# Zero-fill of the first-rows table spread over node finding and the adjacency build, with the build's window stores deferred by one pair

A Trainium2 kernel in raw Bass, reviewed for correctness before it was run.

## The reference

~~~python
import numpy as np
import jax
import jax.numpy as jnp
def _softmax(x, axis=-1):
    return jax.nn.softmax(x, axis=axis)
def _gelu(x):
    return jax.nn.gelu(x, approximate=True)
def _silu(x):
    return jax.nn.silu(x)
def _sigmoid(x):
    return jax.nn.sigmoid(x)
def _layernorm(x, axis=-1, eps=1e-05):
    m = jnp.mean(x, axis=axis, keepdims=True)
    v = jnp.var(x, axis=axis, keepdims=True)
    return (x - m) / jnp.sqrt(v + eps)
def _scatter_add(tgt, idx, src, axis=0):
    return tgt.at[idx].add(src)
def _segment_sum(src, seg, n):
    return jax.ops.segment_sum(src, seg, n)
kernel_name = 'mk_gnn_resnorm_d2_gnn_r8_96c75d'
def setup_inputs(seed: int=0):
    np.random.seed(seed)
    _w = jnp.asarray
    def _rec_inputs():
        import jax
        import jax.numpy as jnp
        _gk = jax.random.key(seed)
        x = -0.0005121 + 1.001 * jax.random.normal(jax.random.fold_in(_gk, 1), (12500, 64), jnp.float32)
        _s = jax.random.randint(jax.random.fold_in(_gk, 2), (200000,), 0, 12500, jnp.int32)
        _d = jax.random.randint(jax.random.fold_in(_gk, 3), (200000,), 0, 12500, jnp.int32)
        _loop = jnp.arange(12500, dtype=jnp.int32)
        src = jnp.concatenate([_s, _d, _loop])
        dst = jnp.concatenate([_d, _s, _loop])
        _o = jnp.argsort(dst, stable=True)
        src = src[_o]
        dst = dst[_o]
        edge_attr_2 = 0.000452788 + 0.999756 * jax.random.normal(jax.random.fold_in(_gk, 11), (412500, 2), jnp.float32)
        edge_attr_64 = -9.77346e-05 + 0.999888 * jax.random.normal(jax.random.fold_in(_gk, 12), (412500, 64), jnp.float32)
        return (x, src, dst, edge_attr_2, edge_attr_64)
    x, src, dst, edge_attr_2, edge_attr_64 = _rec_inputs()
    def _L0_gnn_setup():
        import jax, jax.numpy as jnp
        import numpy as np
        NUM_LAYERS = 3
        def _lightgcn_layer(x, src, dst, num_nodes):
            msgs = x[src]
            summed = jax.ops.segment_sum(msgs, dst, num_segments=num_nodes)
            counts = jax.ops.segment_sum(jnp.ones((src.shape[0],), x.dtype), dst, num_segments=num_nodes)
            denom = jnp.maximum(counts, 1.0)
            return summed / denom[:, None]
        key = jax.random.key(seed)
        k1, k2, k3 = jax.random.split(key, 3)
        N, D, E = (6250, 64, 100000)
        x = jax.random.normal(k1, (N, D), dtype=jnp.float32)
        src = jax.random.randint(k2, (E,), 0, N)
        dst = jax.random.randint(k3, (E,), 0, N)
        edge_index = jnp.stack([src, dst], axis=0).astype(jnp.int64)
        return {'x': x, 'edge_index': edge_index}
    _L0_gnn_all = _L0_gnn_setup()
    _L0_gnn_in = {k: v for k, v in _L0_gnn_all.items() if k in ()}
    del _L0_gnn_all
    def _L1_gnn_setup():
        import jax, jax.numpy as jnp
        import numpy as np
        N = 6250
        E = 100000
        C = 64
        SPACEDIM = 2
        LN_EPS = 1e-05
        def _mlp(x, Wh, bh, Wo, bo, ln_w, ln_b):
            for i in range(Wh.shape[0]):
                x = jax.nn.relu(x @ Wh[i] + bh[i])
            x = x @ Wo + bo
            mu = jnp.mean(x, axis=-1, keepdims=True)
            var = jnp.var(x, axis=-1, keepdims=True)
            return (x - mu) * jax.lax.rsqrt(var + LN_EPS) * ln_w + ln_b
        key = jax.random.key(seed)
        ks = jax.random.split(key, 16)
        s = 1.0 / np.sqrt(C)
        inp = {'x': jax.random.normal(ks[0], (N, C), jnp.float32), 'e': jax.random.normal(ks[1], (E, C), jnp.float32), 'nvec': jax.random.normal(ks[2], (E, SPACEDIM), jnp.float32), 'edge_index': jax.random.randint(ks[3], (2, E), 0, N, jnp.int64), 'flux_Wh': jax.random.normal(ks[4], (3, C, C), jnp.float32) * s, 'flux_bh': jax.random.normal(ks[5], (3, C), jnp.float32) * s, 'flux_Wo': jax.random.normal(ks[6], (C, C * SPACEDIM), jnp.float32) * s, 'flux_bo': jax.random.normal(ks[7], (C * SPACEDIM,), jnp.float32) * s, 'flux_ln_w': jnp.ones((C * SPACEDIM,), jnp.float32), 'flux_ln_b': jnp.zeros((C * SPACEDIM,), jnp.float32), 'a_Wh': jax.random.normal(ks[8], (3, C, C), jnp.float32) * s, 'a_bh': jax.random.normal(ks[9], (3, C), jnp.float32) * s, 'a_Wo': jax.random.normal(ks[10], (C, C), jnp.float32) * s, 'a_bo': jax.random.normal(ks[11], (C,), jnp.float32) * s, 'a_ln_w': jnp.ones((C,), jnp.float32), 'a_ln_b': jnp.zeros((C,), jnp.float32)}
        return inp
    _L1_gnn_all = _L1_gnn_setup()
    _L1_gnn_in = {k: v for k, v in _L1_gnn_all.items() if k in ('flux_Wh', 'flux_bh', 'flux_Wo', 'flux_bo', 'flux_ln_w', 'flux_ln_b', 'a_Wh', 'a_bh', 'a_Wo', 'a_bo', 'a_ln_w', 'a_ln_b')}
    del _L1_gnn_all
    return {'x': x, 'src': src, 'dst': dst, 'edge_attr_2': edge_attr_2, 'edge_attr_64': edge_attr_64, 'L1_gnn_flux_Wh': _L1_gnn_in['flux_Wh'], 'L1_gnn_flux_bh': _L1_gnn_in['flux_bh'], 'L1_gnn_flux_Wo': _L1_gnn_in['flux_Wo'], 'L1_gnn_flux_bo': _L1_gnn_in['flux_bo'], 'L1_gnn_flux_ln_w': _L1_gnn_in['flux_ln_w'], 'L1_gnn_flux_ln_b': _L1_gnn_in['flux_ln_b'], 'L1_gnn_a_Wh': _L1_gnn_in['a_Wh'], 'L1_gnn_a_bh': _L1_gnn_in['a_bh'], 'L1_gnn_a_Wo': _L1_gnn_in['a_Wo'], 'L1_gnn_a_bo': _L1_gnn_in['a_bo'], 'L1_gnn_a_ln_w': _L1_gnn_in['a_ln_w'], 'L1_gnn_a_ln_b': _L1_gnn_in['a_ln_b']}
def reference(x, src, dst, edge_attr_2, edge_attr_64, L1_gnn_flux_Wh, L1_gnn_flux_bh, L1_gnn_flux_Wo, L1_gnn_flux_bo, L1_gnn_flux_ln_w, L1_gnn_flux_ln_b, L1_gnn_a_Wh, L1_gnn_a_bh, L1_gnn_a_Wo, L1_gnn_a_bo, L1_gnn_a_ln_w, L1_gnn_a_ln_b):
    import jax
    import jax.numpy as jnp
    def _L0_gnn_ref(x, edge_index):
        import jax, jax.numpy as jnp
        import numpy as np
        NUM_LAYERS = 3
        def _lightgcn_layer(x, src, dst, num_nodes):
            msgs = x[src]
            summed = jax.ops.segment_sum(msgs, dst, num_segments=num_nodes)
            counts = jax.ops.segment_sum(jnp.ones((src.shape[0],), x.dtype), dst, num_segments=num_nodes)
            denom = jnp.maximum(counts, 1.0)
            return summed / denom[:, None]
        src = edge_index[0]
        dst = edge_index[1]
        n = x.shape[0]
        for _ in range(NUM_LAYERS):
            x = _lightgcn_layer(x, src, dst, n)
        return x
    def _L1_gnn_ref(x, e, nvec, edge_index, flux_Wh, flux_bh, flux_Wo, flux_bo, flux_ln_w, flux_ln_b, a_Wh, a_bh, a_Wo, a_bo, a_ln_w, a_ln_b):
        import jax, jax.numpy as jnp
        import numpy as np
        N = 6250
        E = 100000
        C = 64
        SPACEDIM = 2
        LN_EPS = 1e-05
        def _mlp(x, Wh, bh, Wo, bo, ln_w, ln_b):
            for i in range(Wh.shape[0]):
                x = jax.nn.relu(x @ Wh[i] + bh[i])
            x = x @ Wo + bo
            mu = jnp.mean(x, axis=-1, keepdims=True)
            var = jnp.var(x, axis=-1, keepdims=True)
            return (x - mu) * jax.lax.rsqrt(var + LN_EPS) * ln_w + ln_b
        src = edge_index[0]
        dst = edge_index[1]
        x_send = x[src]
        x_recv = x[dst]
        n_e = x_send.shape[0]
        c = x.shape[1]
        fs = _mlp(x_send, flux_Wh, flux_bh, flux_Wo, flux_bo, flux_ln_w, flux_ln_b)
        fr = _mlp(x_recv, flux_Wh, flux_bh, flux_Wo, flux_bo, flux_ln_w, flux_ln_b)
        flux_send = jnp.einsum('ecd,ed->ec', fs.reshape(n_e, c, SPACEDIM), nvec)
        flux_recv = jnp.einsum('ecd,ed->ec', fr.reshape(n_e, c, SPACEDIM), nvec)
        a_ws = _mlp((x_send + x_recv) * 0.5, a_Wh, a_bh, a_Wo, a_bo, a_ln_w, a_ln_b)
        flux = 0.5 * (flux_send + flux_recv) - 0.5 * a_ws * (x_send - x_recv)
        agg = jax.ops.segment_sum(flux, dst, num_segments=x.shape[0])
        return x + agg
    edge_index = jnp.stack([src, dst])
    x = _layernorm(x + _L0_gnn_ref(x, edge_index), axis=-1)
    x = _layernorm(x + _L1_gnn_ref(x, edge_attr_64, edge_attr_2, edge_index, L1_gnn_flux_Wh, L1_gnn_flux_bh, L1_gnn_flux_Wo, L1_gnn_flux_bo, L1_gnn_flux_ln_w, L1_gnn_flux_ln_b, L1_gnn_a_Wh, L1_gnn_a_bh, L1_gnn_a_Wo, L1_gnn_a_bo, L1_gnn_a_ln_w, L1_gnn_a_ln_b), axis=-1)
    return x
_drawn_inputs = setup_inputs
def setup_inputs(seed=0):
    import zlib
    import numpy as np
    out = dict(_drawn_inputs(seed))
    spreads = {'L1_gnn_flux_ln_w': (1.0, 0.2),
     'L1_gnn_flux_ln_b': (0.0, 0.1),
     'L1_gnn_a_ln_w': (1.0, 0.2),
     'L1_gnn_a_ln_b': (0.0, 0.1)}
    factors = {}
    for name, (base, spread) in spreads.items():
        noise = np.random.default_rng([zlib.crc32(name.encode()), seed]).standard_normal(out[name].shape)
        drawn = base * np.exp(spread * noise) if base else spread * noise
        out[name] = jnp.asarray(drawn.astype(out[name].dtype))
    for name, factor in factors.items():
        out[name] = (out[name] * factor).astype(out[name].dtype)
    return out
~~~

## The kernel before

This version passed the check below.

Parts that the change does not touch are left out, as marked.

~~~python
from contextlib import ExitStack, contextmanager
import concourse.bass as bass
import concourse.mybir as mybir
F32 = mybir.dt.float32
BF16 = mybir.dt.bfloat16
I32 = mybir.dt.int32
ALU = mybir.AluOpType
ACT = mybir.ActivationFunctionType
AX = mybir.AxisListType.X
P = 128
N = 12500
E = 412500
C = 64
K = 16
NB = 4
CH = -(-E // (P * K))
T = CH * K
EP = P * T
J = -(-N // P)
NP = P * J
U8 = mybir.dt.uint8
FP8 = mybir.dt.float8e4
SLOTS = 64
BLK = 32
NBLK = T // BLK
NEAR = 7
MANY = 4
PAIRS = J // 2
GN = 8
STEPS = P // GN
VALS = P + J
AROW = J * P
E_LAST = E - (P - 1) * T
N_LAST = N - (J - 1) * P
W4 = 2 * C + 2
ROW = 5 * C
JG = 14
NG = J // JG
GP = 8
PADP = max(p for p in range(1, P + 1) if 2 * (EP - E) % p == 0)
EPS = 1e-5
PAD_DST = 128 * P - 1
assert J % JG == 0 and CH > NB and P == 128 and J < P and T % BLK == 0 and 2 * SLOTS == P and JG % 2 == 0
CLEARS = 64
Z = T * C // CLEARS
class Chunk:
    def __init__(self, r, place, ring=NB):
        self.r, self.place, self.ring = r, place, ring
# ... lines 49 to 51 left out
        self.turn2 = r * (ring // 2) + place // 2
    def before(self):
        return Chunk(self.r, self.place - 1, self.ring)
def chunks(eng, body, total=CH, ring=NB):
    peel = ring + (total - ring) % ring
    for c in range(peel):
        body(Chunk(0, c, ring))
    with eng.Fori(0, (total - peel) // ring) as r:
        for j in range(ring):
            body(Chunk(r, peel + j, ring))
def early(h, n):
    return isinstance(h.c, int) and h.c < n
@contextmanager
def semaphores(nc):
    held = []
    def sem(name):
        held.append(nc.alloc_semaphore(name))
# ... lines 69 to 81 left out
def build_program(nc, x, src, dst, nvec, fWh, fbh, fWo, fbo, flw, flb, aWh, abh, aWo, abo, alw, alb, out):
    scratch = lambda name, shape, dt=F32: nc.dram_tensor(name, shape, dt).ap()
    X = scratch("x_layer", (NP, C))
    X1 = scratch("x_mid", (NP, C))
    S = scratch("running", (EP, C))
    S4 = scratch("running_flux", (EP, W4))
    B = scratch("first_rows", (EP + NP, C))
    T4 = scratch("table", (NP, ROW))
    NV = scratch("nvec_padded", (EP, 2))
    A = scratch("adjacency", (J * P, AROW), U8)
    FIRST = scratch("block_firsts", (P, NBLK))
    DST = scratch("dst_padded", (EP,))
    SRC2 = scratch("src_split", (EP, 2), BF16)
    SLOT = scratch("slots", (P, PAIRS * 2 * P), BF16)
    top = ExitStack()
    with top:
        sb = lambda name, shape, dt=F32: top.enter_context(nc.sbuf_tensor(name, shape, dt))
        src_sb = sb("src_sb", [P, T], I32)
        keep = sb("keep", [P, T])
        ident = sb("ident", [P, P])
        eps_col = sb("eps_col", [P, 1])
        end_idx = sb("end_idx", [P, J], I32)
        start_idx = sb("start_idx", [P, J], I32)
        has = sb("has", [P, J])
        cnt = sb("cnt", [P, J])
        rcnt = sb("rcnt", [P, J])
        beyond = sb("beyond", [P, 1], I32)
        first_dst = sb("first_dst", [P, 1], I32)
        lead_idx = sb("lead_idx", [P, 1], I32)
        goes_on = sb("goes_on", [P, P])
        passes = sb("passes", [P, P])
        ends_here = sb("ends_here", [P, P])
        run_end = sb("run_end", [P, W4])
        carried = sb("carried", [P, W4])
        ones = sb("ones", [P, P])
        b_zero = nc.alloc_semaphore("b_zero")
        with ExitStack() as ctx:
            sb = lambda name, shape, dt=F32: ctx.enter_context(nc.sbuf_tensor(name, shape, dt))
            src_f = sb("src_f", [P, NEAR + T])
            first_row = sb("first_row", [P, 2 * P])
            zeros = sb("zeros", [P, Z])
            prepare(nc, src, dst, nvec, NV, B, b_zero, FIRST, DST, SRC2, src_sb, src_f, keep, ident, eps_col, first_dst,
                    lead_idx, goes_on, passes, ends_here, ones, first_row, zeros)
            find_nodes(nc, b_zero, FIRST, DST, SRC2, SLOT, src_f, first_row, ident, ones, cnt, has, rcnt, end_idx,
                       start_idx, beyond)
        nc.clear_and_free_semaphores([b_zero])
        nc.all_engine_barrier()
        build_matrix(nc, SLOT, A)
        general = nc.values_load(beyond[0:1, 0:1], min_val=0, max_val=2 * P)
        with nc.If(general == 0):
            nc.all_engine_barrier()
            dense_layers(nc, A, x, X, rcnt)
            nc.all_engine_barrier()
        with nc.Else():
            nc.all_engine_barrier()
            for layer, table in ((1, x), (2, X), (3, X)):
                gcn_pass(nc, f"l{layer}", table, src_sb, keep, S, run_end)
                node_sums(nc, f"n{layer}", S, X, run_end, carried, ident, goes_on, passes, ends_here,
                          lead_idx, end_idx, rcnt)
            nc.all_engine_barrier()
        node_mlps(nc, x, X, X1, T4, B, start_idx, eps_col, ident, fWh, fbh, fWo, fbo, flw, flb,
                  aWh, alw, alb)
        flux_pass(nc, T4, B, NV, S4, src_sb, keep, first_dst, run_end, ident, eps_col,
                  aWh, abh, aWo, abo)
        final(nc, S4, T4, X1, out, run_end, carried, ident, goes_on, passes, ends_here, lead_idx,
              end_idx, has, cnt, eps_col, alw, alb)
def prepare(nc, src, dst, nvec, NV, B, b_zero, FIRST, DST, SRC2, src_sb, src_f, keep, ident, eps_col, first_dst,
            lead_idx, goes_on, passes, ends_here, ones, first_row, zeros):
    with semaphores(nc) as sem_, ExitStack() as ctx:
        sem = lambda name: sem_(f"prep_{name}")
        sb = lambda name, shape, dt=F32: ctx.enter_context(nc.sbuf_tensor(f"prep_{name}", shape, dt))
        wide_src = sb("wide_src", [P, NEAR + T], I32)
        dst_i = sb("dst_i", [P, T], I32)
        dst_f, col = sb("dst_f", [P, T]), sb("col", [P, T])
        low = sb("low", [P, T], I32)
        firsts = sb("firsts", [P, NBLK])
        split = sb("split", [P, T, 2], BF16)
        part_row = sb("part_row", [P, 1])
        lead = sb("lead", [P, 1])
        diag = sb("diag", [P, 2 * P])
        one_part = sb("one_part", [P, P])
        rows_ps = ctx.enter_context(nc.psum_tensor("rows_ps", [P, 2 * P], F32))
# ... lines 164 to 167 left out
        mid = slice(NEAR, NEAR + T)
        block = ctx.enter_context(nc.Block())
        @block.sync
        def _(sp):
            sp.wait_ge(cleared, 2)
            for own, e in ((dst_i[:, :], dst), (wide_src[:, mid], src)):
                sp.dma_start(own[0:P - 1, :], e[0:(P - 1) * T].rearrange("(p t) -> p t", p=P - 1)).then_inc(loaded, 16)
                sp.dma_start(own[P - 1:P, 0:E_LAST], e[(P - 1) * T:E].rearrange("(p t) -> p t", p=1)).then_inc(loaded, 16)
            sp.dma_start(wide_src[1:P, 0:NEAR], src[0:(P - 1) * T].rearrange("(p t) -> p t", p=P - 1)[:, T - NEAR:T]).then_inc(loaded, 16)
            sp.wait_ge(tables, 1)
            sp.dma_start(DST.rearrange("(p t) -> p t", p=P), dst_f[:, :]).then_inc(written, 16)
            sp.wait_ge(tables, 2)
            sp.dma_start(FIRST, firsts[:, :]).then_inc(written, 16)
            sp.wait_ge(tables, 4)
            sp.dma_start(SRC2.rearrange("(p t) c -> p (t c)", p=P), split[:, :, :].rearrange("p t c -> p (t c)")).then_inc(written, 16)
            sp.wait_ge(written, 48)
        @block.scalar
        def _(act):
            act.dma_start(NV[0:E, :], nvec[:, :]).then_inc(nv_done, 16)
            act.wait_ge(zeroed, 1)
            act.dma_start(NV[E:EP, :].rearrange("t c -> (t c)").rearrange("(p t) -> p t", p=PADP),
                          zeros[0:PADP, 0:2 * (EP - E) // PADP]).then_inc(nv_done, 16)
            act.wait_ge(nv_done, 32)
            Bv = B[0:EP, :].rearrange("(p t) c -> p (t c)", p=P)
            for z in range(CLEARS):
                act.dma_start(Bv[:, z * Z:(z + 1) * Z], zeros[:, :]).then_inc(b_zero, 16)
        @block.gpsimd
        def _(pool):
            o = Chain(pool, pool_order)
            pool.memset(zeros[:, :], 0.0).then_inc(zeroed, 1)
            o.link(pool.memset(ident[:, :], 0.0))
            pool.memset(ones[:, :], 1.0).then_inc(consts, 1)
            pool.affine_select(out=ident[:, :], in_=ident[:, :], compare_op=ALU.not_equal, fill=1.0,
                               base=0, pattern=[[-1, P]], channel_multiplier=1).then_inc(consts, 1)
            pool.iota(part_row[:, :], pattern=[[1, 1]], base=0, channel_multiplier=T,
                      allow_small_or_imprecise_dtypes=True).then_inc(consts, 1)
            pool.iota(col[:, :], pattern=[[1, T]], base=0, channel_multiplier=0,
                      allow_small_or_imprecise_dtypes=True).then_inc(consts, 1)
        @block.tensor
        def _(pe):
            pe.wait_ge(consts, 4)
            pe.wait_ge(diag_ready, 2)
            pe.matmul(rows_ps[:, :], ones[:, :], diag[:, :], start=True, stop=True).then_inc(rows_seen, 1)
        @block.vector
        def _(dve):
            o = Chain(dve, order)
            dve.memset(dst_i[:, :], PAD_DST).then_inc(cleared, 1)
            dve.memset(wide_src[:, :], 0).then_inc(cleared, 1)
            dve.memset(eps_col[:, :], EPS)
            dve.memset(keep[:, 0:1], 0.0)
            dve.memset(goes_on[:, 0:1], 0.0)
            dve.memset(passes[:, 0:1], 0.0)
# ... lines 220 to 224 left out
            dve.wait_ge(consts, 4)
            dve.tensor_scalar(diag[:, 0:P], ident[:, :], dst_f[:, 0:1], None, ALU.mult).then_inc(diag_ready, 1)
            dve.tensor_scalar(diag[:, P:2 * P], ident[:, :], dst_f[:, T - 1:T], None, ALU.mult).then_inc(diag_ready, 1)
            o.link(dve.tensor_scalar(low[:, :], wide_src[:, mid], P - 1, None, ALU.bitwise_and))
            dve.tensor_copy(split[:, :, 0], low[:, :]).then_inc(tables, 1)
            dve.wait_ge(tables, 3)
            o.link(dve.tensor_scalar(low[:, :], wide_src[:, mid], 7, None, ALU.logical_shift_right))
            dve.tensor_copy(split[:, :, 1], low[:, :]).then_inc(tables, 1)
            dve.tensor_copy(src_sb[:, :], wide_src[:, mid])
            dve.tensor_tensor(keep[:, 1:T], dst_f[:, 1:T], dst_f[:, 0:T - 1], ALU.is_equal)
            dve.tensor_copy(first_dst[:, :], dst_i[:, 0:1])
            o.link(dve.tensor_copy(src_f[:, :], wide_src[:, :]))
            o.link(dve.scalar_tensor_tensor(col[:, :], dst_f[:, :], float(NP), col[:, :], ALU.is_ge, ALU.mult))
            o.link(dve.tensor_tensor(src_f[:, mid], src_f[:, mid], col[:, :], ALU.add))
            o.link(dve.tensor_scalar(col[:, :], dst_f[:, :], dst_f[:, 0:1], None, ALU.is_equal))
            o.link(dve.tensor_reduce(lead[:, :], col[:, :], AX, ALU.add))
            o.link(dve.tensor_scalar(lead[:, :], lead[:, :], part_row[:, 0:1], -1.0, ALU.add, ALU.add))
            dve.tensor_copy(lead_idx[:, :], lead[:, :])
            dve.wait_ge(rows_seen, 1)
            o.link(dve.tensor_copy(first_row[:, :], rows_ps[:, :]))
            fr, lr = first_row[:, 0:P], first_row[:, P:2 * P]
            o.link(dve.tensor_tensor(one_part[:, :], fr, lr, ALU.is_equal))
            o.link(dve.tensor_tensor(goes_on[:, 1:P], fr[:, 1:P], lr[:, 0:P - 1], ALU.is_equal))
            o.link(dve.tensor_tensor(passes[:, 1:P], goes_on[:, 1:P], one_part[:, 0:P - 1], ALU.mult))
            o.link(dve.tensor_scalar(ends_here[:, 0:P - 1], passes[:, 1:P], -1.0, 1.0, ALU.mult, ALU.add))
def find_nodes(nc, b_zero, FIRST, DST, SRC2, SLOT, src_f, first_row, ident, ones, cnt, has, rcnt, end_idx,
               start_idx, beyond):
    with semaphores(nc) as sem_, ExitStack() as ctx:
        sem = lambda name: sem_(f"find_{name}")
        sb = lambda name, shape, dt=F32: ctx.enter_context(nc.sbuf_tensor(f"find_{name}", shape, dt))
        node_id, start, at = sb("node_id", [P, J]), sb("start", [P, J + 1]), sb("at", [P, J])
        slot_id = sb("slot_id", [P, SLOTS])
        idx = [sb(f"idx{i}", [P, J], I32) for i in range(3)]
        less = sb("less", [P, JG, P])
        less2 = sb("less2", [P, JG, P])
        firsts, near = sb("firsts", [P, J, NBLK]), sb("near", [P, J, BLK])
        picked = sb("picked", [P, J, SLOTS, 2], BF16)
        mask = sb("mask", [P, JG, SLOTS], BF16)
        down, wrap = sb("down", [P, P]), sb("wrap", [P, P])
        ident_bf = sb("ident_bf", [P, P], BF16)
        turned_sb = sb("turned_sb", [P, PAIRS, 2, P], BF16)
        same, same_sum = sb("same", [P, T], BF16), sb("same_sum", [P, T], BF16)
        hits, most, t, u, end = sb("hits", [P, NBLK]), sb("most", [P, 1]), sb("t", [P, J]), sb("u", [P, J]), sb("end", [P, J])
        big = sb("big", [P, 1])
        end_ps, any_ps = (ctx.enter_context(nc.psum_tensor(n, [P, J], F32)) for n in ("end_ps", "any_ps"))
        turned_ps = [ctx.enter_context(nc.psum_tensor(f"turned_ps{i}", [P, 2, P], F32)) for i in range(2)]
# ... lines 271 to 274 left out
        fetched = [[sem(f"fetched{i}_{g}") for g in range(NG)] for i in range(3)]
        block = ctx.enter_context(nc.Block())
        @block.gpsimd
        def _(pool):
# ... lines 279 to 287 left out
            pool.memset(wrap[0:1, P - 1:P], 1.0).then_inc(consts, 1)
            views = (FIRST, DST.rearrange("(e o) -> e o", o=1), SRC2)
            for i, (table, rows) in enumerate(zip(views, (firsts, near, picked))):
                for g in range(NG):
                    pool.wait_ge(found[i], g + 1)
                    for j in range(g * JG, (g + 1) * JG):
                        into = rows[:, j, :] if i < 2 else rows[:, j, :, :].rearrange("p s c -> p (s c)")
                        pool.indirect_dma_start(into, None, table,
                                                bass.IndirectOffsetOnAxis(ap=idx[i][:, j:j + 1], axis=0))\
                            .then_inc(fetched[i][g], 16)
        @block.tensor
        def _(pe):
# ... lines 300 to 303 left out
            pe.wait_ge(asked, 1)
            pe.matmul(any_ps[:, 0:1], ones[:, :], big[:, :], start=True, stop=True).then_inc(told, 1)
            for q in range(PAIRS):
                pe.wait_ge(masked, 2 * q // JG + 1)
                if q >= 2:
                    pe.wait_ge(taken, q - 1)
                for i in range(2):
                    mm = pe.matmul(turned_ps[q % 2][:, i, :], picked[:, 2 * q:2 * q + 2, :, i].rearrange("p j s -> p (j s)"),
                                   ident_bf[:, :], start=True, stop=True)
                mm.then_inc(turned, 1)
        @block.scalar
        def _(act):
            for q in range(PAIRS):
                act.wait_ge(turned, q + 1)
                act.activation(turned_sb[:, q, :, :], turned_ps[q % 2][:, :, :], ACT.Copy).then_inc(taken, 1)
        @block.sync
        def _(sp):
            sp.wait_ge(taken, PAIRS)
            sp.dma_start(SLOT, turned_sb[:, :, :, :].rearrange("p q i n -> p (q i n)")).then_inc(slots_out, 16)
            sp.wait_ge(slots_out, 16)
            sp.wait_ge(b_zero, 16 * CLEARS)
        @block.vector
        def _(dve):
            o = Chain(dve, order)
            dve.wait_ge(consts, 4)
            o.link(dve.tensor_copy(ident_bf[:, :], ident[:, :]))
            o.link(dve.memset(start[:, J:J + 1], float(E)))
            for i in range(3):
                for g in range(NG):
                    js = slice(g * JG, (g + 1) * JG)
                    if i:
                        dve.wait_ge(fetched[i - 1][g], 16 * JG)
                    n = (P, NBLK, BLK)[i]
                    keys = (first_row[:, 0:P].unsqueeze(1).broadcast_to([P, JG, P]), firsts[:, js, :], near[:, js, :])[i]
                    buf = (less if g % 2 else less2)[:, :, 0:n]
                    o.link(dve.tensor_tensor(buf, keys, node_id[:, js].unsqueeze(2).broadcast_to([P, JG, n]), ALU.is_lt))
# ... lines 340 to 352 left out
            for d in range(1, NEAR + 1):
                into = same_sum if d == 1 else same
                o.link(dve.tensor_tensor(into[:, :], src_f[:, NEAR:NEAR + T], src_f[:, NEAR - d:NEAR - d + T], ALU.is_equal))
                if d > 1:
                    o.link(dve.tensor_tensor(same_sum[:, :], same_sum[:, :], same[:, :], ALU.add))
# ... lines 358 to 361 left out
            o.link(dve.tensor_copy(end[:, :], end_ps[:, :]))
            o.link(dve.tensor_tensor(cnt[:, :], end[:, :], start[:, 0:J], ALU.subtract))
            o.link(dve.tensor_reduce(big[:, :], cnt[:, :], AX, ALU.max))
            o.link(dve.tensor_scalar(big[:, :], big[:, :], float(SLOTS), None, ALU.is_gt))
            dve.tensor_tensor(big[:, :], big[:, :], most[:, :], ALU.add).then_inc(asked, 1)
            for g in range(NG):
                js = slice(g * JG, (g + 1) * JG)
                dve.wait_ge(fetched[2][g], 16 * JG)
                o.link(dve.tensor_tensor(mask[:, :, :], slot_id[:, :].unsqueeze(1).broadcast_to([P, JG, SLOTS]),
                                         cnt[:, js].unsqueeze(2).broadcast_to([P, JG, SLOTS]), ALU.is_lt))
                o.link(dve.scalar_tensor_tensor(picked[:, js, :, 0], picked[:, js, :, 0], 1.0, mask[:, :, :], ALU.add, ALU.mult))
                dve.sem_inc(masked, 1)
            dve.wait_ge(told, 1)
            o.link(dve.tensor_copy(beyond[:, :], any_ps[:, 0:1]))
            o.link(dve.tensor_scalar(has[:, :], cnt[:, :], 0.0, None, ALU.is_gt))
            o.link(dve.tensor_scalar(t[:, :], cnt[:, :], 1.0, None, ALU.max))
            o.link(dve.reciprocal(t[:, :], t[:, :]))
            o.link(dve.tensor_tensor(rcnt[:, :], t[:, :], has[:, :], ALU.mult))
            o.link(dve.tensor_scalar(t[:, :], end[:, :], -1.0, 0.0, ALU.add, ALU.max))
            o.link(dve.tensor_copy(end_idx[:, :], t[:, :]))
            o.link(dve.tensor_scalar(u[:, :], node_id[:, :], float(EP), None, ALU.add))
            o.link(dve.tensor_tensor(t[:, :], start[:, 0:J], u[:, :], ALU.subtract))
            o.link(dve.tensor_tensor(t[:, :], t[:, :], has[:, :], ALU.mult))
            o.link(dve.tensor_tensor(t[:, :], t[:, :], u[:, :], ALU.add))
            o.link(dve.tensor_copy(start_idx[:, :], t[:, :]))
def build_matrix(nc, SLOT, A):
    with semaphores(nc) as sem_, ExitStack() as ctx:
        sem = lambda name: sem_(f"bld_{name}")
        sb = lambda name, shape, dt=F32: ctx.enter_context(nc.sbuf_tensor(f"bld_{name}", shape, dt))
        slot = sb("slot", [P, 2, 2, P], BF16)
        hot = sb("hot", [P, 2, VALS, P], BF16)
        win = sb("win", [P, 2, 2, J, P], U8)
        count = [[ctx.enter_context(nc.psum_tensor(f"count{s}_{half}", [P, 2, 512], F32)) for half in range(2)]
                 for s in range(2)]
        hot_ready, hot_used, counted, taken = (sem(n) for n in ("hot_ready", "hot_used", "counted", "taken"))
        issued, storing = sem("issued"), sem("storing")
        brought, stored = ([sem(f"{n}{b}") for b in range(2)] for n in ("brought", "stored"))
        block = ctx.enter_context(nc.Block())
        @block.sync
        def _(sp):
            def store(h):
                sp.wait_ge(taken, (h.c + 1) * 2 * STEPS)
                sp.sem_inc(storing, 1)
                for half in range(2):
                    sp.dma_start(A[bass.ds((2 * h.c + half) * P, P), :],
                                 win[:, h.b, half, :, :].rearrange("p j n -> p (j n)")).then_inc(stored[h.b], 16)
            def step(h):
                if not early(h, 2):
                    sp.wait_ge(hot_ready, h.c - 1)
                    sp.sem_inc(storing, 1)
                sp.dma_start(slot[:, h.b, :, :].rearrange("p i n -> p (i n)"),
                             SLOT[:, bass.ds(h.c * 2 * P, 2 * P)]).then_inc(brought[h.b], 16)
                if not early(h, 1):
                    store(h.before())
            chunks(sp, step, PAIRS, 2)
            store(Chunk(0, PAIRS - 1, 2))
            for b in range(2):
                sp.wait_ge(stored[b], 32 * len(range(b, PAIRS, 2)))
        @block.vector
        def _(dve):
            def step(h):
                dve.wait_ge(brought[h.b], 16 * (h.turn + 1))
                if not early(h, 2):
                    dve.wait_ge(hot_used, h.c - 1)
                for v in range(VALS):
                    low = v < P
                    ins = dve.tensor_scalar(hot[:, h.b, v, :], slot[:, h.b, 0 if low else 1, :],
                                            float(v + 1 if low else v - P), None, ALU.is_equal)
                ins.then_inc(hot_ready, 1)
            chunks(dve, step, PAIRS, 2)
        @block.tensor
        def _(pe):
            def step(h):
                pe.wait_ge(hot_ready, h.c + 1)
                for s in range(STEPS):
                    if s >= 2 or not early(h, 1):
                        pe.wait_ge(taken, h.c * 2 * STEPS + 2 * (s - 1))
                    for i in range(GN):
                        n = s * GN + i
                        for half in range(2):
                            r = slice(half * SLOTS, (half + 1) * SLOTS)
                            to = count[s % 2][half][:, i // 4, (i % 4) * J:(i % 4 + 1) * J]
                            mm = pe.matmul(to, hot[r, h.b, 0:P, n], hot[r, h.b, P:VALS, n], start=True, stop=True)
                            if i == GN - 1:
                                mm.then_inc(counted, 1)
                pe.sem_inc(hot_used, 1)
            chunks(pe, step, PAIRS, 2)
        @block.scalar
        def _(act):
            def step(h):
                if not early(h, 2):
                    act.wait_ge(stored[h.b], 32 * h.turn)
                for s in range(STEPS):
                    for half in range(2):
                        act.wait_ge(counted, h.c * 2 * STEPS + 2 * s + half + 1)
                        act.sem_inc(issued, 1)
                        to = win[:, h.b, half, :, s * GN:(s + 1) * GN].bitcast(FP8).rearrange("p j (b n) -> p b n j", b=2)
                        act.activation(to, count[s % 2][half][:, :, 0:4 * J].rearrange("p b (n j) -> p b n j", n=4),
                                       ACT.Copy, saturate=True).then_inc(taken, 1)
            chunks(act, step, PAIRS, 2)
def split3(o, dve, whole, parts, rest):
    o.link(dve.tensor_copy(parts[0], whole))
    o.link(dve.tensor_tensor(rest, whole, parts[0], ALU.subtract))
    o.link(dve.tensor_copy(parts[1], rest))
    o.link(dve.tensor_tensor(rest, rest, parts[1], ALU.subtract))
    o.link(dve.tensor_copy(parts[2], rest))
def dense_layers(nc, A, x, X, rcnt):
    with ExitStack() as ctx:
        sb = lambda name, shape, dt=F32: ctx.enter_context(nc.sbuf_tensor(f"d_{name}", shape, dt))
        parts = [sb(f"parts{i}", [P, J, 3 * C], BF16) for i in range(2)]
        with semaphores(nc) as sem_, ExitStack() as ctx2:
            x0 = ctx2.enter_context(nc.sbuf_tensor("d_x0", [P, J, C], F32))
            cleared, loaded, order = sem_("d_cleared"), sem_("d_loaded"), sem_("d_order")
            block = ctx2.enter_context(nc.Block())
            @block.sync
            def _(sp):
# ... lines 478 to 490 left out
        acc = [ctx.enter_context(nc.psum_tensor(f"d_acc{i}", [P, 512], F32)) for i in range(2)]
        for layer in range(3):
            now, new = parts[layer % 2], parts[1 - layer % 2]
            with semaphores(nc) as sem_, nc.Block() as block:
# ... lines 495 to 499 left out
                def _(sp):
                    def step(h):
                        if not early(h, 2):
                            sp.wait_ge(summed, h.c - 1)
                        sp.dma_start(win[:, h.b, :], A[bass.ds(h.c * P, P), :]).then_inc(brought[h.b], 16)
                    chunks(sp, step, J, 2)
                @block.tensor
                def _(pe):
                    def step(h):
                        pe.wait_ge(brought[h.b], 16 * (h.turn + 1))
                        if not early(h, 2):
                            pe.wait_ge(made, h.c - 1)
                        pe.sem_inc(issued, 1)
# ... lines 513 to 518 left out
                def _(dve):
                    o = Chain(dve, order)
                    def step(h):
                        o.at(h.c * 7)
                        dve.wait_ge(summed, h.c + 1)
                        if last and not early(h, 2):
                            dve.wait_ge(stored, 16 * (h.c - 1))
                        xh = xw[:, h.b, :]
                        o.link(dve.tensor_reduce(xh, acc[h.b][:, 0:3 * C].rearrange("p (t c) -> p c t", t=3), AX, ALU.add))
                        o.link(dve.tensor_scalar(xh, xh, rcnt[:, bass.ds(h.c, 1)], None, ALU.mult))
                        split3(o, dve, xh, [xp[:, h.b, i * C:(i + 1) * C] for i in range(3)], rest[:, :])
                        dve.tensor_copy(new[:, bass.ds(h.c, 1), :], xp[:, h.b, :].unsqueeze(1)).then_inc(made, 1)
                        dve.wait_ge(made, h.c + 1)
                    chunks(dve, step, J, 2)
                if last:
                    @block.scalar
                    def _(act):
                        def step(h):
                            act.wait_ge(made, h.c + 1)
                            act.dma_start(X[bass.ds(h.c * P, P), :], xw[:, h.b, :]).then_inc(stored, 16)
                            act.wait_ge(stored, 16 * (h.c + 1))
                        chunks(act, step, J, 2)
def gcn_pass(nc, tag, table, src_sb, keep, S, run_end):
    with semaphores(nc) as sem_, ExitStack() as ctx:
        sem = lambda name: sem_(f"{tag}_{name}")
        sb = lambda name, shape, dt=F32: ctx.enter_context(nc.sbuf_tensor(f"{tag}_{name}", shape, dt))
# ... lines 545 to 554 left out
        with nc.Block() as block:
            @block.sync
            def _(sp):
                def store(c, b):
                    sp.wait_ge(summed, c + 1)
                    sp.dma_start(Sv[:, bass.ds(c * (K * C), K * C)],
                                 rows[:, b, :, :].rearrange("p k c -> p (k c)")).then_inc(stored[b], 16)
                def step(h):
                    if not (early(h, NB)):
                        sp.wait_ge(summed, h.c - (NB - 1))
                    sp.dma_start(idx[:, h.b, :], src_sb[:, bass.ds(h.c * K, K)]).then_inc(idx_ready[h.b], 16)
                    if not (early(h, 3)):
                        store(h.c - 3, (h.b + 1) % NB)
# ... lines 568 to 605 left out
def mend(nc, sem_, ctx, tag, S, width, run_end, carried, ident, goes_on, passes, ends_here, lead_idx, mended):
    sem = lambda name: sem_(f"{tag}_m_{name}")
    sb = lambda name, shape, dt=F32: ctx.enter_context(nc.sbuf_tensor(f"{tag}_m_{name}", shape, dt))
    parts = [(lo, min(lo + P, width)) for lo in range(0, width, P)]
    n = len(parts)
    turned_ps = [ctx.enter_context(nc.psum_tensor(f"{tag}_m_turned{i}", [P, P], F32)) for i in range(n)]
    back_ps = [ctx.enter_context(nc.psum_tensor(f"{tag}_m_back{i}", [P, P], F32)) for i in range(n)]
# ... lines 613 to 615 left out
    def pe_part(pe):
        for i, (lo, hi) in enumerate(parts):
            pe.transpose(turned_ps[i][0:hi - lo, :], run_end[:, lo:hi], ident[:, :]).then_inc(turned, 1)
        for i, (lo, hi) in enumerate(parts):
            w = hi - lo
            pe.wait_ge(swept, i + 1)
            pe.transpose(back_ps[i][:, 0:w], coming[0:w, i, :], ident[0:w, 0:w]).then_inc(turned_back, 1)
    def dve_part(dve):
        o = Chain(dve, order)
# ... lines 625 to 640 left out
def node_sums(nc, tag, S, X, run_end, carried, ident, goes_on, passes, ends_here, lead_idx, end_idx, rcnt):
    with semaphores(nc) as sem_, ExitStack() as ctx:
        sem = lambda name: sem_(f"{tag}_{name}")
        sb = lambda name, shape, dt=F32: ctx.enter_context(nc.sbuf_tensor(f"{tag}_{name}", shape, dt))
# ... lines 645 to 654 left out
        def _(dve):
            dve_part(dve)
            for g in range(NG):
                js = slice(g * JG, (g + 1) * JG)
                dve.wait_ge(fetched[g], 16 * JG)
                dve.tensor_tensor(sums[:, js, :], sums[:, js, :],
                                  rcnt[:, js].unsqueeze(2).broadcast_to([P, JG, C]), ALU.mult).then_inc(scaled, 1)
        @block.gpsimd
        def _(pool):
# ... lines 664 to 675 left out
def layer_norm(o, dve, h, sq, stat, mean, eps_col, root, n):
    G = h.shape[1]
# ... lines 678 to 688 left out
def node_mlps(nc, x, X, X1, T4, B, start_idx, eps_col, ident, fWh, fbh, fWo, fbo, flw, flb, aWh, alw, alb):
    PAD_J = -(-J // GP) * GP
    NGP = PAD_J // GP
    with semaphores(nc) as sem_, ExitStack() as ctx:
        sem = lambda name: sem_(f"mlp_{name}")
        sb = lambda name, shape, dt=F32: ctx.enter_context(nc.sbuf_tensor(f"mlp_{name}", shape, dt))
        ps = lambda name, shape: ctx.enter_context(nc.psum_tensor(f"mlp_{name}", shape, F32))
# ... lines 696 to 698 left out
        W = sb("W", [P, 3, P])
        WY = sb("WY", [P, P])
        WO = sb("WO", [P, 2, 2 * C])
# ... lines 702 to 719 left out
        S_ = {k: sem(k) for k in names.split()}
# ... lines 721 to 725 left out
        def _(sp):
            L = S_["loaded"]
# ... lines 728 to 801 left out
        def _(act):
            act.wait_ge(S_["squares"], 1)
            act.activation(stat[:, :], stat[:, :], ACT.Sqrt, bias=eps_col[:, 0:1], scale=1.0 / C).then_inc(S_["rooted"], 1)
            for g in range(NGP):
                act.wait_ge(S_["turned"], g + 1)
# ... lines 807 to 816 left out
                act.wait_ge(S_["var2"], g + 1)
                act.activation(ssq[:, :], ssq[:, :], ACT.Sqrt, bias=eps_col[:, 0:1], scale=1.0 / (2 * C)).then_inc(S_["std_ready"], 1)
        @block.tensor
        def _(pe):
# ... lines 821 to 858 left out
def flux_pass(nc, T4, B, NV, S4, src_sb, keep, first_dst, run_end, ident, eps_col, aWh, abh, aWo, abo):
    Q = K // 2
    H = K * C // 512
    with semaphores(nc) as sem_, ExitStack() as ctx:
        sem = lambda name: sem_(f"flux_{name}")
        sb = lambda name, shape, dt=F32: ctx.enter_context(nc.sbuf_tensor(f"flux_{name}", shape, dt))
        ps = lambda name, shape: ctx.enter_context(nc.psum_tensor(f"flux_{name}", shape, F32))
# ... lines 866 to 883 left out
        W = sb("W", [P, 2, P])
        WO = sb("WO", [P, P])
# ... lines 886 to 895 left out
        S_ = {k: sem(k) for k in names.split()}
# ... lines 897 to 905 left out
        def _(sp):
            L = S_["loaded"]
# ... lines 908 to 915 left out
            sp.dma_start(bo[:, :], abo.partition_broadcast(P)).then_inc(L, 16)
            def store(c, b):
                sp.wait_ge(S_["turned_out"], c + 1)
                sp.dma_start(S4v[:, bass.ds(c * (K * W4), K * W4)],
                             row_out[:, b, :, :].rearrange("p k c -> p (k c)")).then_inc(stored[b], 16)
            def step(h):
                if not early(h, NB):
                    sp.wait_ge(S_["summed"], h.c - (NB - 1))
                sp.dma_start(idx[:, h.b, :], src_sb[:, bass.ds(h.c * K, K)]).then_inc(idx_ready[h.b], 16)
                sp.dma_start(nv[:, h.b, :, :].rearrange("p k c -> p (k c)"),
                             NVv[:, bass.ds(h.c * (2 * K), 2 * K)]).then_inc(nv_ready[h.b], 16)
                if not early(h, 2):
                    sp.wait_ge(S_["y_turned"], h.c - 1)
                sp.dma_start(yr[:, h.b2, :, :].rearrange("p k c -> p (k c)"),
                             Bv[:, bass.ds(h.c * (K * C), K * C)]).then_inc(yr_ready[h.b2], 16)
                if not early(h, 3):
                    store(h.c - 3, (h.b2 + 1) % 2)
# ... lines 933 to 981 left out
        def _(act):
# ... lines 983 to 996 left out
            def layers(h):
# ... lines 998 to 1026 left out
                act.wait_ge(S_["ssq_ready"], h.c + 1)
                act.activation(ssq[:, :], ssq[:, :], ACT.Sqrt, bias=eps_col[:, 0:1], scale=1.0 / C).then_inc(S_["std_ready"], 1)
            def step(h):
                turn_y(h)
# ... lines 1031 to 1035 left out
        A_STEPS = 5
        B_STEPS = 7
# ... lines 1038 to 1121 left out
def final(nc, S4, T4, X1, out, run_end, carried, ident, goes_on, passes, ends_here, lead_idx, end_idx,
          has, cnt, eps_col, alw, alb):
    with semaphores(nc) as sem_, ExitStack() as ctx:
        sem = lambda name: sem_(f"fin_{name}")
        sb = lambda name, shape, dt=F32: ctx.enter_context(nc.sbuf_tensor(f"fin_{name}", shape, dt))
# ... lines 1127 to 1168 left out
        def _(act):
            for g in range(NG):
                act.wait_ge(squares, g + 1)
                act.activation(stat[:, :], stat[:, :], ACT.Sqrt, bias=eps_col[:, 0:1], scale=1.0 / C).then_inc(rooted, 1)
        @block.vector
        def _(dve):
# ... lines 1175 to 1201 left out
_INS = ["x", "src", "dst", "edge_attr_2"] + [f"L1_gnn_{n}" for n in (
    "flux_Wh", "flux_bh", "flux_Wo", "flux_bo", "flux_ln_w", "flux_ln_b",
    "a_Wh", "a_bh", "a_Wo", "a_bo", "a_ln_w", "a_ln_b")]
def kernel(**inputs):
# ... lines 1206 to 1211 left out
    for name in _INS:
        a = _np.ascontiguousarray(inputs[name])
        arrays[f"in_{name}"] = a
        args.append(nc.dram_tensor(f"in_{name}", a.shape, _mybir.dt.from_np(a.dtype), kind="ExternalInput").ap())
    args.append(nc.dram_tensor("out_0", (N, C), F32, kind="ExternalOutput").ap())
# ... lines 1217 to 1220 left out
~~~

## The change

The 64 DMAs that zero `B[0:EP]` used to be issued together in `prepare` and awaited in `find_nodes`. Now 15 are issued from the sync queue in `find_nodes`, and one per pair from the scalar queue in `build_matrix`, so the fill overlaps the compute of the adjacency build. `zeros` and `b_zero` live until the build ends, where the scalar engine waits for the full count. The sync engine also stores each window two steps after its slot load instead of one, so slot prefetch is not held behind the stores.

~~~diff
--- before.py
+++ after.py
@@ -114,20 +114,22 @@
         run_end = sb("run_end", [P, W4])
         carried = sb("carried", [P, W4])
         ones = sb("ones", [P, P])
         b_zero = nc.alloc_semaphore("b_zero")
+        front = ExitStack()
+        zeros = front.enter_context(nc.sbuf_tensor("zeros", [P, Z], F32))
         with ExitStack() as ctx:
             sb = lambda name, shape, dt=F32: ctx.enter_context(nc.sbuf_tensor(name, shape, dt))
             src_f = sb("src_f", [P, NEAR + T])
             first_row = sb("first_row", [P, 2 * P])
-            zeros = sb("zeros", [P, Z])
-            prepare(nc, src, dst, nvec, NV, B, b_zero, FIRST, DST, SRC2, src_sb, src_f, keep, ident, eps_col, first_dst,
+            prepare(nc, src, dst, nvec, NV, FIRST, DST, SRC2, src_sb, src_f, keep, ident, eps_col, first_dst,
                     lead_idx, goes_on, passes, ends_here, ones, first_row, zeros)
-            find_nodes(nc, b_zero, FIRST, DST, SRC2, SLOT, src_f, first_row, ident, ones, cnt, has, rcnt, end_idx,
+            find_nodes(nc, B, b_zero, zeros, FIRST, DST, SRC2, SLOT, src_f, first_row, ident, ones, cnt, has, rcnt, end_idx,
                        start_idx, beyond)
+        build_matrix(nc, SLOT, A, B, b_zero, zeros)
         nc.clear_and_free_semaphores([b_zero])
         nc.all_engine_barrier()
-        build_matrix(nc, SLOT, A)
+        front.close()
         general = nc.values_load(beyond[0:1, 0:1], min_val=0, max_val=2 * P)
         with nc.If(general == 0):
             nc.all_engine_barrier()
             dense_layers(nc, A, x, X, rcnt)
@@ -144,9 +146,9 @@
         flux_pass(nc, T4, B, NV, S4, src_sb, keep, first_dst, run_end, ident, eps_col,
                   aWh, abh, aWo, abo)
         final(nc, S4, T4, X1, out, run_end, carried, ident, goes_on, passes, ends_here, lead_idx,
               end_idx, has, cnt, eps_col, alw, alb)
-def prepare(nc, src, dst, nvec, NV, B, b_zero, FIRST, DST, SRC2, src_sb, src_f, keep, ident, eps_col, first_dst,
+def prepare(nc, src, dst, nvec, NV, FIRST, DST, SRC2, src_sb, src_f, keep, ident, eps_col, first_dst,
             lead_idx, goes_on, passes, ends_here, ones, first_row, zeros):
     with semaphores(nc) as sem_, ExitStack() as ctx:
         sem = lambda name: sem_(f"prep_{name}")
         sb = lambda name, shape, dt=F32: ctx.enter_context(nc.sbuf_tensor(f"prep_{name}", shape, dt))
@@ -187,11 +189,8 @@
             act.wait_ge(zeroed, 1)
             act.dma_start(NV[E:EP, :].rearrange("t c -> (t c)").rearrange("(p t) -> p t", p=PADP),
                           zeros[0:PADP, 0:2 * (EP - E) // PADP]).then_inc(nv_done, 16)
             act.wait_ge(nv_done, 32)
-            Bv = B[0:EP, :].rearrange("(p t) c -> p (t c)", p=P)
-            for z in range(CLEARS):
-                act.dma_start(Bv[:, z * Z:(z + 1) * Z], zeros[:, :]).then_inc(b_zero, 16)
         @block.gpsimd
         def _(pool):
             o = Chain(pool, pool_order)
             pool.memset(zeros[:, :], 0.0).then_inc(zeroed, 1)
@@ -246,9 +245,9 @@
             o.link(dve.tensor_tensor(one_part[:, :], fr, lr, ALU.is_equal))
             o.link(dve.tensor_tensor(goes_on[:, 1:P], fr[:, 1:P], lr[:, 0:P - 1], ALU.is_equal))
             o.link(dve.tensor_tensor(passes[:, 1:P], goes_on[:, 1:P], one_part[:, 0:P - 1], ALU.mult))
             o.link(dve.tensor_scalar(ends_here[:, 0:P - 1], passes[:, 1:P], -1.0, 1.0, ALU.mult, ALU.add))
-def find_nodes(nc, b_zero, FIRST, DST, SRC2, SLOT, src_f, first_row, ident, ones, cnt, has, rcnt, end_idx,
+def find_nodes(nc, B, b_zero, zeros, FIRST, DST, SRC2, SLOT, src_f, first_row, ident, ones, cnt, has, rcnt, end_idx,
                start_idx, beyond):
     with semaphores(nc) as sem_, ExitStack() as ctx:
         sem = lambda name: sem_(f"find_{name}")
         sb = lambda name, shape, dt=F32: ctx.enter_context(nc.sbuf_tensor(f"find_{name}", shape, dt))
@@ -317,12 +316,13 @@
                 act.wait_ge(turned, q + 1)
                 act.activation(turned_sb[:, q, :, :], turned_ps[q % 2][:, :, :], ACT.Copy).then_inc(taken, 1)
         @block.sync
         def _(sp):
+            for z in range(CLEARS - PAIRS):
+                sp.dma_start(B[0:EP, :].rearrange("(p t) c -> p (t c)", p=P)[:, z * Z:(z + 1) * Z], zeros[:, :]).then_inc(b_zero, 16)
             sp.wait_ge(taken, PAIRS)
             sp.dma_start(SLOT, turned_sb[:, :, :, :].rearrange("p q i n -> p (q i n)")).then_inc(slots_out, 16)
             sp.wait_ge(slots_out, 16)
-            sp.wait_ge(b_zero, 16 * CLEARS)
         @block.vector
         def _(dve):
             o = Chain(dve, order)
             dve.wait_ge(consts, 4)
@@ -383,9 +383,9 @@
             o.link(dve.tensor_tensor(t[:, :], start[:, 0:J], u[:, :], ALU.subtract))
             o.link(dve.tensor_tensor(t[:, :], t[:, :], has[:, :], ALU.mult))
             o.link(dve.tensor_tensor(t[:, :], t[:, :], u[:, :], ALU.add))
             o.link(dve.tensor_copy(start_idx[:, :], t[:, :]))
-def build_matrix(nc, SLOT, A):
+def build_matrix(nc, SLOT, A, B, b_zero, zeros):
     with semaphores(nc) as sem_, ExitStack() as ctx:
         sem = lambda name: sem_(f"bld_{name}")
         sb = lambda name, shape, dt=F32: ctx.enter_context(nc.sbuf_tensor(f"bld_{name}", shape, dt))
         slot = sb("slot", [P, 2, 2, P], BF16)
@@ -410,12 +410,13 @@
                     sp.wait_ge(hot_ready, h.c - 1)
                     sp.sem_inc(storing, 1)
                 sp.dma_start(slot[:, h.b, :, :].rearrange("p i n -> p (i n)"),
                              SLOT[:, bass.ds(h.c * 2 * P, 2 * P)]).then_inc(brought[h.b], 16)
-                if not early(h, 1):
-                    store(h.before())
+                if not early(h, 2):
+                    store(h.before().before())
             chunks(sp, step, PAIRS, 2)
-            store(Chunk(0, PAIRS - 1, 2))
+            for c in range(PAIRS - 2, PAIRS):
+                store(Chunk(0, c, 2))
             for b in range(2):
                 sp.wait_ge(stored[b], 32 * len(range(b, PAIRS, 2)))
         @block.vector
         def _(dve):
@@ -447,8 +448,9 @@
                 pe.sem_inc(hot_used, 1)
             chunks(pe, step, PAIRS, 2)
         @block.scalar
         def _(act):
+            Bv = B[0:EP, :].rearrange("(p t) c -> p (t c)", p=P)
             def step(h):
                 if not early(h, 2):
                     act.wait_ge(stored[h.b], 32 * h.turn)
                 for s in range(STEPS):
@@ -457,9 +459,11 @@
                         act.sem_inc(issued, 1)
                         to = win[:, h.b, half, :, s * GN:(s + 1) * GN].bitcast(FP8).rearrange("p j (b n) -> p b n j", b=2)
                         act.activation(to, count[s % 2][half][:, :, 0:4 * J].rearrange("p b (n j) -> p b n j", n=4),
                                        ACT.Copy, saturate=True).then_inc(taken, 1)
+                act.dma_start(Bv[:, bass.ds((h.c + CLEARS - PAIRS) * Z, Z)], zeros[:, :]).then_inc(b_zero, 16)
             chunks(act, step, PAIRS, 2)
+            act.wait_ge(b_zero, 16 * CLEARS)
 def split3(o, dve, whole, parts, rest):
     o.link(dve.tensor_copy(parts[0], whole))
     o.link(dve.tensor_tensor(rest, whole, parts[0], ALU.subtract))
     o.link(dve.tensor_copy(parts[1], rest))
~~~

## The check

The check is the build for the chip, then a run in the instruction-level simulator with its race detector on. The run must end, and the outputs must be finite and agree with the reference within bounds. The ways it can end:

A. it passes
B. a data race: two accesses to the same memory (SBUF, PSUM or DRAM) that nothing orders, a PSUM bank conflict among them
C. a semaphore race: a wait that different increments can meet, or an increment or clear that is not ordered with a wait and can change what the wait sees
D. deadlock or hang: instructions wait on each other for ever, whether the build finds the cycle, the simulator stops, or the run times out
E. NaN or inf turns up in an output or on the way
F. wrong values: finite, but they differ from the reference by more than the check allows
G. a read of memory that was never written or still holds another tile's data, or an access out of bounds
H. the build refuses the kernel: no space, an operand or instruction that the hardware rules do not allow, or a check of the builder such as low-precision accumulation
I. the chip stops the program with an error

## The review, before the run

Constants: T = 3232, J = 98, PAIRS = 49, STEPS = 16, CLEARS = 64, Z = 3232.

**Coverage of the zero-fill.** `find_nodes` clears z = 0..14. `build_matrix` clears `(h.c + CLEARS - PAIRS)`, which is 15..63 for c = 0..48. The last slice ends at 64·3232 = T·C. The slices are disjoint, leave no gap and stay in bounds.

**`b_zero`.** Increments total 15·16 + 49·16 = 1024, and the only wait is `act.wait_ge(b_zero, 16 * CLEARS)`. Two queues feed the semaphore, but only the complete sum meets the wait, so completion order is irrelevant. The clear comes after the build's block and semaphore exit, followed by `nc.all_engine_barrier()`. Fill DMAs already crossed a block boundary in flight before the change.

**Dropped barrier before `build_matrix`.** The explicit barrier moved behind the build. `prepare` and `find_nodes` were already adjacent with nothing explicit between them, although the pool queue reads FIRST/DST/SRC2 that sync wrote. The omitted exit code must therefore already join the engines. SLOT is also awaited by `sp.wait_ge(slots_out, 16)`.

**`zeros`.** The pool memset is awaited by act in `prepare` (`zeroed`), so the phase join orders it before the new readers. Nothing rewrites it, and `front.close()` follows the final wait and barrier. Allocation stays last-in, first-out.

**Store deferral.** `chunks(…, PAIRS, 2)` peels 3, then runs 23 trips of two at places 3 and 4. `h.before().before()` gives places 1 and 2 in the loop and place 0 at peeled c = 2. That is chunk c−2 with the same parity. The tail stores 47 and 48, so every chunk is stored once. Final waits are 32·25 and 32·24, matching the increments.

**Deadlock.** Act at step c needs `stored[h.b] >= 32 * h.turn`, meaning store c−2. Sync issues that store at step c, after slot load c. The load needs `hot_ready >= c-1` and the store needs `taken >= (c-1)*32`; both come from step c−2. The preceding sync step needs act only through c−3. DVE step c needs slot c, which is issued before that step's store. No cycle exists, including at c = 2, 47 and 48.

**Reuse of `win`, `slot` and `hot`.** Act overwrites a `win` buffer only after both halves of store c−2 land. The next store on the same semaphore needs act to have passed that wait, so increments of different turns cannot mix. `slot` still waits for DVE step c−2. `hot` and the PSUM `count` banks keep their handshakes.

**SBUF, the place that deserves the least trust.** The build now coexists with 12,928 bytes of `zeros` per partition:
- The persistent tensors take about 31.7 KB with 32-byte padding.
- `slot` is 1,024, `hot` is 115,712 and `win` is 50,176.
- The total is about 211,550 bytes.

The Trainium skill's "SBUF — State Buffer" page gives 224 KiB less 16 KiB of descriptor scratch, or 212,992. It fits with about 1.4 KB spare, and even 128-byte padding gives about 212,608. The earlier version already needed about 198.6 KB, so a 192 KiB limit is not in force. `find_nodes` already held `zeros`, and later phases start after it is freed.

**PSUM.** The build's eight banks are unchanged.

**Build-level checks.** Signatures and call orders match for all three functions. A dynamic column slice of a rearranged DRAM view and a dynamic DMA on act in a loop both have precedents (`Sv[:, bass.ds(...)]`, and the X store in `dense_layers`).

**Numerics.** No arithmetic changes. `B[0:EP]` is fully zero before `node_mlps` uses it.

Chances: A 84%, B 3%, C 4%, D 2%, E 0.5%, F 1%, G 1%, H 4%, I 0.5%.

Forecast: A

## The result

The version failed with a data race.

~~~text
RaceCondition: Single-core race (core 0)
WRITE(bld_hot) without proper synchronization with prior op READ(bld_hot) which is PE instruction #327, but this WRITE is only synchronized with PE instructions through #326.
Prior Instruction I-3233 :  PE Matmult wait:S[bld_taken]>=26 out=[dt.float32@count0_0_set:[[1024, 128], [1, 98]]] in=[dt.bfloat16@bld_hot_set+16496:[[57856, 64], [128, 98]], dt.bfloat16@bld_hot_set+112:[[57856, 64], [128, 128]]] start_tensor_calc=True stop_tensor_calc=True tile_size=(64, 128) tile_position=(0, 0) 
Current Instruction I-2290 : DVE TensorScalarPtr wait:S[bld_hot_used]>=1 out=[dt.bfloat16@bld_hot_set:[[57856, 128], [1, 128]]] in=[dt.bfloat16@bld_slot_set:[[512, 128], [1, 128]], 1] op0=AluOpType.is_equal reverse0=False op1=AluOpType.bypass reverse1=False apply_transpose=False is_tensor_scalar_addr=False is_scalar_tensor_tensor=False is_tensor_tensor_scan=False negate_second_output=False 
~~~

## The repair

A later version passed the same check. Against the failing version:

~~~diff
--- before.py
+++ after.py
@@ -387,19 +387,19 @@
 def build_matrix(nc, SLOT, A, B, b_zero, zeros):
     with semaphores(nc) as sem_, ExitStack() as ctx:
         sem = lambda name: sem_(f"bld_{name}")
         sb = lambda name, shape, dt=F32: ctx.enter_context(nc.sbuf_tensor(f"bld_{name}", shape, dt))
         slot = sb("slot", [P, 2, 2, P], BF16)
         hot = sb("hot", [P, 2, VALS, P], BF16)
         win = sb("win", [P, 2, 2, J, P], U8)
         count = [[ctx.enter_context(nc.psum_tensor(f"count{s}_{half}", [P, 2, 512], F32)) for half in range(2)]
                  for s in range(2)]
-        hot_ready, hot_used, counted, taken = (sem(n) for n in ("hot_ready", "hot_used", "counted", "taken"))
+        hot_ready, counted, taken = (sem(n) for n in ("hot_ready", "counted", "taken"))
         issued, storing = sem("issued"), sem("storing")
         brought, stored = ([sem(f"{n}{b}") for b in range(2)] for n in ("brought", "stored"))
         block = ctx.enter_context(nc.Block())
         @block.sync
         def _(sp):
             def store(h):
                 sp.wait_ge(taken, (h.c + 1) * 2 * STEPS)
                 sp.sem_inc(storing, 1)
                 for half in range(2):
@@ -417,19 +417,19 @@
             for c in range(PAIRS - 2, PAIRS):
                 store(Chunk(0, c, 2))
             for b in range(2):
                 sp.wait_ge(stored[b], 32 * len(range(b, PAIRS, 2)))
         @block.vector
         def _(dve):
             def step(h):
                 dve.wait_ge(brought[h.b], 16 * (h.turn + 1))
                 if not early(h, 2):
-                    dve.wait_ge(hot_used, h.c - 1)
+                    dve.wait_ge(counted, (h.c - 1) * 2 * STEPS)
                 for v in range(VALS):
                     low = v < P
                     ins = dve.tensor_scalar(hot[:, h.b, v, :], slot[:, h.b, 0 if low else 1, :],
                                             float(v + 1 if low else v - P), None, ALU.is_equal)
                 ins.then_inc(hot_ready, 1)
             chunks(dve, step, PAIRS, 2)
         @block.tensor
         def _(pe):
             def step(h):
@@ -439,19 +439,18 @@
                         pe.wait_ge(taken, h.c * 2 * STEPS + 2 * (s - 1))
                     for i in range(GN):
                         n = s * GN + i
                         for half in range(2):
                             r = slice(half * SLOTS, (half + 1) * SLOTS)
                             to = count[s % 2][half][:, i // 4, (i % 4) * J:(i % 4 + 1) * J]
                             mm = pe.matmul(to, hot[r, h.b, 0:P, n], hot[r, h.b, P:VALS, n], start=True, stop=True)
                             if i == GN - 1:
                                 mm.then_inc(counted, 1)
-                pe.sem_inc(hot_used, 1)
             chunks(pe, step, PAIRS, 2)
         @block.scalar
         def _(act):
             Bv = B[0:EP, :].rearrange("(p t) c -> p (t c)", p=P)
             def step(h):
                 if not early(h, 2):
                     act.wait_ge(stored[h.b], 32 * h.turn)
                 for s in range(STEPS):
                     for half in range(2):
~~~

## Which parts matter

Each of these was run through the same check:

- only the part of the repair at lines 426 to 426 (from `dve.wait_ge(hot_used, h.c - 1)`) of the failing version: passed the check
- only the part of the repair at lines 448 to 448 (from `pe.sem_inc(hot_used, 1)`) of the failing version: deadlocked ("DeadlockException: Deadlock detected! / simulate(): machine quiescent with 17 timeline(s) still parked — deadlock: /   core 0 I-1794: parked on SemWait { wait: SyncWait { sync_type: semaphore, id: 101, ant_name: Some("bld_hot_ready"), wait_mode: sem_ge_reg, wait_value: None, wait_reg: Some("SP_tmp_1762") }, receive_overhead_ns: 0 }")

## Why

**The fault.** DVE protects `hot` with `dve.wait_ge(hot_used, h.c - 1)`, and PE raises that semaphore with a standalone `pe.sem_inc(hot_used, 1)`. No matmul carries that increment, so reaching it does not show that the preceding matmuls have finished reading `hot`. The line was already there in the passing version. The change removed another ordering that had covered for it.

**What covered it before.** At step c, sync loaded `slot` for pair c, then ran `store(h.before())`. The load for pair 2 therefore followed `store` of pair 0 at step 1, with its wait `taken >= 32`. ACT makes the 32nd `taken` increment only after `counted >= 32`, and `counted` is attached to matmuls. DVE step 2 waits on `brought[h.b]` for that load, so it followed every matmul of pair 0.

**What the change did.** With `store(h.before().before())`, the store of pair 0 stands in sync's step 2, after the load for pair 2. For c of 3 or more, the load follows only the store of pair c−3, with `taken >= (c-2)*32`. Pair c−2, which used the same half of `hot`, is no longer covered. Only `hot_used` is left.

**Decoding the message.**
- The write waits on `bld_hot_used>=1`, so `h.c - 1` is 1 and the pair is 2. It writes at offset 0 and compares with 1, so it is v = 0 in half 0 of `hot`.
- The matmul reads `hot` from offset 112, and from 16496 = 128·128 + 112, on 64 partitions starting at the tensor's first. That is n = 112 = 14·8, so s = 14, i = 0 and half 0.
- Its wait `taken>=26` is `0*32 + 2*(14-1)`, so it belongs to pair 0.
- The write covers columns 0 to 127 of v = 0, so it overlaps column 112.

Before its increment PE also passes the s = 15 wait, `taken >= 28`. That proves steps 0 to 13 complete and nothing later. This fits a bound that stops just before the first matmul of step 14. The 32 matmuls of steps 14 and 15 are left unproved.

**The repair.** `dve.wait_ge(counted, (h.c - 1) * 2 * STEPS)` waits for all 32 increments of every pair through c−2. Each rides on a matmul with `i == GN - 1`. The last one of a pair is on the pair's last matmul, and matmuls complete in program order. At pair 2 the wait is for 32, which only that last matmul of pair 0 supplies. This orders the read before the write, so it is a cure. That line alone passed the check.

Removing `pe.sem_inc(hot_used, 1)` and the semaphore's name is tidying. Removing the increment alone deadlocked. In code order DVE's step 2 waits on `hot_used` before writing `hot` and before its `hot_ready` increment, and nothing raises `hot_used` any more. Sync's step 4, inside the loop, waits for `hot_ready >= 3` before its load. So sync waits for DVE, and DVE waits for an increment that no longer exists. The parked register wait on `bld_hot_ready` fits this, though its value is not printed.

The zero-fill, the lifetime of `zeros`, the moved barrier and the deferred store all remain in the version that passed.

**Not settled.** No run isolates the store deferral. Restoring the old store order in the failing version is not run. It should hide the weak semaphore again rather than mend it.

## On a chip

It could do harm on a chip: the Trainium skill's "PSUM — Partial Sum Buffer" page says semaphore ops run on the sequencer, which waits only for earlier instructions to be dispatched, so such an increment can fire while matmuls are in flight. DVE could then overwrite one-hot values that pair 0's last matmuls still read, giving wrong adjacency counts. This rests on that page and the code; no chip run is shown, so how often the timing would line up is open.

## The review in hindsight

The step that went wrong is "`hot` and the PSUM `count` banks keep their handshakes." For `hot`, it assumed that `hot_used >= 1` means pair 0's matmuls have finished. The printed code shows otherwise: `mm.then_inc(counted, 1)` is attached to a matmul, while `pe.sem_inc(hot_used, 1)` stands alone after the loops.

The review had the other half in hand. It wrote that slot load c "is issued before that step's store", but used this only to rule out a deadlock. Asking what the old order had guaranteed would have shown that DVE's `brought` wait used to imply `taken >= (c-1)*32`, and that after the deferral it implies only `(c-2)*32`. Trying to prove the last read of `hot` by pair 0 from the remaining waits stops at `taken >= 28`, which leaves steps 14 and 15 open.

It named SBUF space as the place deserving least trust and gave B 3%. The counts for the zero-fill, the stores and the `stored` semaphores were sound.

## What to carry to other kernels

When a change moves a wait or a store within one engine's program, list what every later instruction on that engine used to inherit from it, and re-prove each buffer's reuse without it. For each "buffer is free" semaphore, check that the increment rides on the last instruction that uses the buffer or, where that last use is compute and not a DMA, on a later compute instruction of that engine, or comes behind a wait or an explicit drain that covers that last use; a standalone `sem_inc` after the matmuls, with no such wait or drain before it, does not show that they have completed. A handshake left untouched can become the only guard and fail there, and its wait should move to a semaphore attached to the matmuls, as `counted` is here.
